# A change to a kernel

A Trainium2 kernel in Tile for eight cores. Each change is traced through the code before it is run; then its result is given, and at the end why.

## The inputs

From the reference program:

~~~python
kernel_name = 'mk_vit_tower_cls_d1_tok_img256_84b0ac'
~~~

The reference program's inputs, by name, type and shape, before any split over the cores:

~~~text
x: bfloat16 [16, 512, 512, 1]
cls_tok: bfloat16 [1, 1, 256]
L0_tok_pos_emb: bfloat16 [4096, 64]
L0_tok_dense_w: bfloat16 [256, 256]
L0_tok_dense_b: bfloat16 [256]
L0_attn_W_Q: bfloat16 [256, 256]
L0_attn_W_K: bfloat16 [256, 256]
L0_attn_W_V: bfloat16 [256, 256]
L0_ffn_router_w: bfloat16 [8, 256]
L0_ffn_w1: bfloat16 [8, 256, 256]
L0_ffn_b1: bfloat16 [8, 256]
L0_ffn_w2: bfloat16 [8, 256, 256]
L0_ffn_b2: bfloat16 [8, 256]
~~~

## The kernel

This version passes the check below.

~~~python
import numpy as np
import ml_dtypes
import concourse.bass as bass
from concourse import mybir
from concourse.replica_groups import get_cc_xor_peer_info
F32 = mybir.dt.float32
BF = mybir.dt.bfloat16
ALU = mybir.AluOpType
ACT = mybir.ActivationFunctionType
AX = mybir.AxisListType
S = 1025
D = 256
NI = 2
NE = 8
GAMMA = 0.96875
def input_shard_spec():
    return {"x": (("core_a", "core_b", "hbm"), None, None, None)}
def _tables():
    inv = 1.0 / 10000.0 ** (np.arange(0, D, 2, dtype=np.float64) / D)
    n = np.arange(S, dtype=np.float64)
    ang = n[None, :] * inv[:, None]
    gq = GAMMA ** (n - 512.0)
    gk = GAMMA ** (512.0 - n)
    c, s = np.cos(ang), np.sin(ang)
    t = np.stack([c * gq, s * gq, c * gk, s * gk], axis=1)
    return t.astype(np.float32).astype(ml_dtypes.bfloat16)
def _indicator():
    r = np.zeros((2, 256), np.float32)
    r[0, 1:] = 1.0
    r[1, 0] = 1.0
    return r.astype(ml_dtypes.bfloat16)
def kernel(tc, ins, outs):
    nc = tc.nc
    out = outs[0]
    x = ins["x"]
    bf = ml_dtypes.bfloat16
    tab_d = nc.inline_tensor(_tables(), name="ropetab")
    ident_d = nc.inline_tensor(np.eye(128, dtype=np.float32).astype(bf), name="ident")
    caus_d = nc.inline_tensor(np.triu(np.ones((128, 128), np.float32)).astype(bf), name="causal")
    ind_d = nc.inline_tensor(_indicator(), name="indic")
    land = [nc.dram_tensor(f"land{s}", [7, n, D], BF, kind="Internal")
            for s, n in enumerate((512, 512, 512, 256, 128, 128, 2))]
    with (
        tc.collective(replica_groups=[list(range(8))], shared_outs=[ld[:] for ld in land], sems=7) as cc,
        tc.sbuf_pool(name="per", bufs=1) as per,
        tc.sbuf_pool(name="wk", bufs=2) as wk,
        tc.psum_pool(name="ps", bufs=1) as pp,
    ):
        NB = {"g": 2, "mh": 2, "acc": 4}
        def ps(shape=None, dt=F32, tag="g"):
            return pp.tile(shape or [128, 512], dt, name="ps_" + tag, tag=tag, bufs=NB[tag])
        XI = [per.tile([128, 2048], BF, name=f"XI{i}") for i in range(NI)]
        PI = per.tile([128, 64, 32], BF, name="PI")
        Wd = per.tile([128, 2, D], BF, name="Wd")
        def load_x(i, eng):
            xv = x[i, :, :, 0].rearrange("(gh q r) w -> q gh (r w)", q=4, r=4)
            eng.dma_start(out=XI[i][:], in_=xv)
        def load_pos(q, eng):
            pv = ins["L0_tok_pos_emb"][:, :].rearrange("(gh eh ew) (qh r) -> eh qh gh ew r", gh=32, eh=2, qh=2)
            eng.dma_start(out=PI[32 * q:32 * q + 32], in_=pv[q // 2, q % 2])
        BC = per.tile([2, D], BF, name="BC")
        nc.gpsimd.dma_start(out=BC[0:1], in_=ins["L0_tok_dense_b"][:].unsqueeze(0))
        nc.gpsimd.dma_start(out=BC[1:2], in_=ins["cls_tok"][0])
        ind = per.tile([2, 256], BF, name="indt")
        nc.gpsimd.dma_start(out=ind[:], in_=ind_d[:, :])
        load_x(0, nc.sync)
        load_pos(0, nc.scalar)
        load_pos(1, nc.sync)
        load_pos(2, nc.scalar)
        load_pos(3, nc.sync)
        wdv = ins["L0_tok_dense_w"][:, :].rearrange("(q h w) n -> h q w n", q=4, h=2)
        for h in range(2):
            nc.gpsimd.dma_start(out=Wd[:, h], in_=wdv[h])
        ident = per.tile([128, 128], BF, name="identt")
        nc.scalar.dma_start(out=ident[:], in_=ident_d[:, :])
        Wqkv = []
        for nm in ("Q", "K", "V"):
            w = per.tile([128, 2, D], BF, name=f"W{nm}")
            nc.scalar.dma_start(out=w[:], in_=ins[f"L0_attn_W_{nm}"][:, :].rearrange("(k p) n -> p k n", p=128))
            Wqkv.append(w)
        WQ, WK, WV = Wqkv
        load_x(1, nc.sync)
        tab = per.tile([128, 4, S], BF, name="tab")
        nc.sync.dma_start(out=tab[:, :, 0:512], in_=tab_d[:, :, 0:512])
        caus = per.tile([128, 128], BF, name="caust")
        nc.gpsimd.dma_start(out=caus[:], in_=caus_d[:, :])
        RB = per.tile([16, D], BF, name="RB")
        nc.gpsimd.dma_start(out=RB[0:8], in_=ins["L0_ffn_router_w"][:, :])
        nc.gpsimd.dma_start(out=RB[8:16], in_=ins["L0_ffn_b1"][:, :])
        B2 = per.tile([NE, D], BF, name="B2")
        nc.gpsimd.dma_start(out=B2[:], in_=ins["L0_ffn_b2"][:, :])
        nc.sync.dma_start(out=tab[:, :, 512:S], in_=tab_d[:, :, 512:S])
        W1 = per.tile([128, NE, 2, D], BF, name="W1")
        W2 = per.tile([128, NE, 2, D], BF, name="W2")
        nc.sync.dma_start(out=W1[:], in_=ins["L0_ffn_w1"][:, :, :].rearrange("e (k p) n -> p e k n", p=128))
        nc.sync.dma_start(out=W2[:], in_=ins["L0_ffn_w2"][:, :, :].rearrange("e (k p) n -> p e k n", p=128))
        PT = [per.tile([128, 2, S], BF, name=f"PT{i}") for i in range(NI)]
        KT = [per.tile([128, 2, 1024], BF, name=f"KT{i}") for i in range(NI)]
        V = [per.tile([128, 8, D], BF, name=f"V{i}") for i in range(NI)]
        rwT = per.tile([128, 2, NE], BF, name="rwT")
        b1T = per.tile([128, 2, NE], F32, name="b1T")
        L = per.tile([128, NI, 9, 2], BF, name="L")
        nc.gpsimd.memset(L[:], 0.0)
        for i in range(NI):
            nc.gpsimd.memset(PT[i][:, :, 0:1], 0.0)
        nhalf = per.tile([128, 1], F32, name="nhalf")
        nc.vector.memset(nhalf[:], -0.5)
        pre = per.tile([128, 1], F32, name="pre")
        wz = per.tile([128, 512], BF, name="wz")
        nc.vector.memset(wz[:], 0.0)
        def warm(n, rhs):
            for _ in range(n):
                p = ps(tag="mh")
                nc.tensor.matmul(p[:], wz[:, 0:128], rhs, start=True, stop=True)
        def tokenize(i):
            for h in range(2):
                xv = XI[i][:, 1024 * h:1024 * h + 1024]
                x4 = xv.rearrange("p (y e c) -> p y e c", y=2, c=8)
                nc.vector.tensor_tensor(
                    x4, x4, PI[:, :, 16 * h:16 * h + 16].rearrange("p e (y c) -> p y e c", y=2), ALU.add)
                nc.vector.transpose(
                    PT[i][:, h, 1:S].rearrange("p (gh gw) -> p gw gh", gw=32),
                    xv.rearrange("p (y g w) -> p g y w", y=2, w=16))
        def ln_stats(hs, rows, tag):
            n = len(hs)
            st = wk.tile([128, n, 6], F32, name="st" + tag)
            mv = wk.tile([128, n, 2], F32, name="mv" + tag)
            rs = wk.tile([128, n], F32, name="rs" + tag)
            for a, h in enumerate(hs):
                nc.vector.bn_stats(st[:rows, a], h)
            for a in range(n):
                nc.vector.bn_aggr(mv[:rows, a], st[:rows, a])
            nb = wk.tile([128, n], F32, name="nb" + tag)
            nc.vector.tensor_scalar(rs[:rows], mv[:rows, :, 1], 1e-5, None, ALU.add)
            nc.vector.tensor_scalar(nb[:rows], mv[:rows, :, 0], -1.0, None, ALU.mult)
            nc.gpsimd.tensor_tensor(rs[:rows], rs[:rows], nhalf[:rows].to_broadcast([rows, n]), ALU.pow)
            nc.gpsimd.tensor_tensor(nb[:rows], nb[:rows], rs[:rows], ALU.mult)
            return mv, rs, nb
        def rope(q, dst, ti, tcol, n):
            C = tab[:, 2 * ti, tcol].unsqueeze(1).to_broadcast([128, 2, n])
            Sn = tab[:, 2 * ti + 1, tcol].unsqueeze(1).to_broadcast([128, 2, n])
            m1 = wk.tile([128, 2, 512], BF, name="m1")
            m2 = wk.tile([128, 2, 512], BF, name="m2")
            nc.vector.tensor_tensor(m1[:, :, :n], q, C, ALU.mult)
            nc.vector.tensor_tensor(m2[:, :, :n], q, Sn, ALU.mult)
            nc.vector.tensor_tensor(dst[:, 0], m1[:, 0, :n], m2[:, 1, :n], ALU.subtract)
            nc.vector.tensor_tensor(dst[:, 1], m1[:, 1, :n], m2[:, 0, :n], ALU.add)
        def gates(lgp, rows, n, tag):
            g = lambda nm, dt=F32, w=NE: wk.tile([128, n, w], dt, name=nm + tag)[:rows]
            lg, tp, d, e, f, z = g("lg"), g("tp"), g("gd"), g("ge"), g("gf"), g("gz", w=2)
            cw = g("cw", BF)
            nc.vector.tensor_copy(lg, lgp)
            for a in range(n):
                nc.vector.max(tp[:, a], lg[:, a])
            bc = [rows, n, NE]
            nc.vector.tensor_tensor(d, tp[:, :, 0:1].to_broadcast(bc), lg, ALU.subtract)
            nc.scalar.activation(d, d, ACT.Tanh, scale=0.5)
            nc.vector.tensor_tensor(f, lg, tp[:, :, 1:2].to_broadcast(bc), ALU.is_ge)
            nc.vector.tensor_scalar(e, d, 1.0, None, ALU.add)
            nc.vector.reciprocal(e, e)
            nc.vector.tensor_scalar(d, d, -1.0, 1.0, ALU.mult, ALU.add)
            nc.vector.tensor_tensor(e, e, d, ALU.mult)
            nc.vector.tensor_reduce(z[:, :, 0:1], e, AX.X, ALU.add)
            nc.vector.tensor_tensor(e, e, f, ALU.mult)
            nc.vector.tensor_reduce(z[:, :, 1:2], e, AX.X, ALU.add)
            nc.vector.scalar_tensor_tensor(z[:, :, 1:2], z[:, :, 0:1], 1e-12, z[:, :, 1:2], ALU.mult, ALU.max)
            nc.vector.reciprocal(z[:, :, 1:2], z[:, :, 1:2])
            nc.vector.tensor_tensor(cw, e, z[:, :, 1:2].to_broadcast(bc), ALU.mult)
            return cw
        def gate_bcast(cw, rows, n, blk, cbw, cbname):
            p = ps([NE, 512], BF)
            for a in range(n):
                nc.tensor.transpose(p[:, rows * a:rows * a + rows], cw[:, a], ident[:rows, :rows])
            w = n * rows
            ct = wk.tile([NE, cbw], BF, name="ct" + cbname)
            nc.vector.tensor_copy(ct[:, :w], p[:, :w])
            cb = wk.tile([128, NE, cbw], BF, name="cb" + cbname)
            dd = nc.dram_tensor(f"ctd{blk}", [NE, w], BF, kind="Internal")
            nc.sync.dma_start(out=dd[:, :], in_=ct[:, :w])
            nc.sync.dma_start(out=cb[:, :, :w], in_=dd[:, :].partition_broadcast(128))
            return ct, cb
        class Block:
            def __init__(self, b):
                self.b, (self.i, self.g) = b, divmod(b, 2)
            def p0(self):
                i, g = self.i, self.g
                self.H = [ps([128, 2, D], tag="acc") for _ in range(2)]
                for a in range(4):
                    j = 4 * g + a
                    o = self.H[a // 2][:, a % 2]
                    nc.tensor.matmul(o, ind[:, 128 * (j > 0):128 * (j > 0) + 128], BC[:],
                                     start=a % 2 == 0, stop=False, skip_group_check=True)
                    for k in range(2):
                        nc.tensor.matmul(o, PT[i][:, k, 128 * j:128 * j + 128], Wd[:, k],
                                         start=False, stop=k == 1, skip_group_check=True)
                self.hs = [self.H[a // 2][:, a % 2] for a in range(4)]
                self.xn = wk.tile([128, 4, D], BF, name="xn")
                self.ln = [ln_stats(self.hs[2 * h:2 * h + 2], 128, f"a{h}") for h in range(2)]
            def p0n(self):
                for h in range(2):
                    mv, rs, nb = self.ln[h]
                    for c in range(2):
                        a = 2 * h + c
                        nc.scalar.activation(self.xn[:, a], self.hs[a], ACT.Identity,
                                             bias=nb[:, c:c + 1], scale=rs[:, c:c + 1])
            def _transpose(self, src, name):
                dst = wk.tile([128, 2, 512], BF, name=name)
                for h in range(2):
                    p = ps([128, 2, 256], BF)
                    for c in range(2):
                        a = 2 * h + c
                        for k in range(2):
                            nc.tensor.transpose(p[:, k, 128 * c:128 * c + 128],
                                                src[:, a, 128 * k:128 * k + 128], ident[:])
                    nc.scalar.copy(dst[:, :, 256 * h:256 * h + 256], p[:])
                return dst
            def p1(self):
                self.X = self._transpose(self.xn, "X1T")
            def _qk(self, w, dst, ti):
                q = wk.tile([128, 2, 512], BF, name="qraw")
                for hh in range(2):
                    p = ps()
                    for k in range(2):
                        nc.tensor.matmul(p[:], w[:, k].rearrange("p (i two) -> p two i", two=2)[:, hh],
                                         self.X[:, k], start=k == 0, stop=k == 1)
                    nc.scalar.copy(q[:, hh], p[:])
                rope(q[:], dst, ti, slice(512 * self.g, 512 * self.g + 512), 512)
            def p2(self):
                self.Q = wk.tile([128, 2, 512], BF, name="QT")
                self._qk(WQ, self.Q, 0)
            def p3(self):
                self._qk(WK, KT[self.i][:, :, 512 * self.g:512 * self.g + 512], 1)
            def p4(self):
                for h in range(2):
                    p = ps([128, 2, D])
                    for a in range(2):
                        c = 128 * (2 * h + a)
                        for k in range(2):
                            nc.tensor.matmul(p[:, a], self.X[:, k, c:c + 128], WV[:, k],
                                             start=k == 0, stop=k == 1)
                    j = 4 * self.g + 2 * h
                    nc.scalar.copy(V[self.i][:, j:j + 2], p[:])
            def p5(self, part):
                g = self.g
                if part == 0:
                    self.ST = wk.tile([128, 8, 512], BF, name="ST", bufs=1)
                js = [[0, 1], [2, 3]][part] if g == 0 else [[0, 1, 2, 3], [4, 5, 6, 7]][part]
                for j in js:
                    o = max(0, 128 * (j - 4 * g))
                    p = ps()
                    for k in range(2):
                        nc.tensor.matmul(p[:, o:512], KT[self.i][:, k, 128 * j:128 * j + 128],
                                         self.Q[:, k, o:512], start=k == 0, stop=k == 1)
                    if j >= 4 * g:
                        nc.vector.tensor_tensor(self.ST[:, j, o:o + 128], p[:, o:o + 128], caus[:], ALU.mult)
                        o += 128
                    if o < 512:
                        nc.scalar.copy(self.ST[:, j, o:512], p[:, o:512])
            def p6(self):
                for a in range(4):
                    last = 4 * self.g + a
                    for j in range(last + 1):
                        nc.tensor.matmul(self.hs[a], self.ST[:, j, 128 * a:128 * a + 128], V[self.i][:, j],
                                         start=False, stop=j == last, skip_group_check=True)
                self.tn = wk.tile([128, 4, D], BF, name="tn")
                self.HT = wk.tile([128, 4, D], F32, name="HT")
                self.ln = [ln_stats(self.hs[2 * h:2 * h + 2], 128, f"b{h}") for h in range(2)]
                for h in range(2):
                    mv, rs, nb = self.ln[h]
                    for c in range(2):
                        a = 2 * h + c
                        nc.vector.tensor_scalar(self.tn[:, a], self.hs[a], mv[:, c, 0:1], rs[:, c:c + 1],
                                                ALU.subtract, ALU.mult)
            def p6h(self):
                for h in range(2):
                    mv, rs, nb = self.ln[h]
                    s1 = wk.tile([128, 2], F32, name=f"s1{h}")
                    nc.gpsimd.tensor_scalar(s1[:], rs[:], 1.0, None, ALU.add)
                    for c in range(2):
                        a = 2 * h + c
                        nc.scalar.activation(self.HT[:, a], self.hs[a], ACT.Identity,
                                             bias=nb[:, c:c + 1], scale=s1[:, c:c + 1])
            def p7(self):
                self.T2 = self._transpose(self.tn, "T2")
            def p8(self):
                p = ps([128, 4, NE])
                for a in range(4):
                    for k in range(2):
                        nc.tensor.matmul(p[:, a], self.T2[:, k, 128 * a:128 * a + 128], rwT[:, k],
                                         start=k == 0, stop=k == 1)
                self.cw = gates(p[:], 128, 4, "m")
            def p9(self):
                self.ct, self.cb = gate_bcast(self.cw, 128, 4, self.b, 512, "m")
            def g1(self, e, ts=range(4)):
                if e == 0:
                    self.hT = [None] * NE
                lo, n = 128 * ts[0], 128 * len(ts)
                self.hT[e] = hT = wk.tile([128, 2, 512], BF, name="hT", bufs=4)
                for f in range(2):
                    p = ps(tag="mh")
                    for k in range(2):
                        nc.tensor.matmul(p[:, :n], W1[:, e, k, 128 * f:128 * f + 128], self.T2[:, k, lo:lo + n],
                                         start=k == 0, stop=k == 1)
                    nc.scalar.activation(hT[:, f, :n], p[:, :n], ACT.Gelu, bias=b1T[:, f, e:e + 1])
                nc.vector.tensor_tensor(hT[:, :, :n], hT[:, :, :n],
                                        self.cb[:, e, lo:lo + n].unsqueeze(1).to_broadcast([128, 2, n]), ALU.mult)
            def g2(self, e, ts=range(4)):
                if e == 0:
                    self.Y = {}
                    for a in ts:
                        if a % 2 == 0:
                            y = ps([128, 2, D], tag="acc")
                        self.Y[a] = y[:, a % 2]
                        nc.tensor.matmul(self.Y[a], self.ct[:, 128 * a:128 * a + 128], B2[:],
                                         start=a % 2 == 0, stop=False, skip_group_check=True)
                for a in ts:
                    c = 128 * (a - ts[0])
                    for f in range(2):
                        nc.tensor.matmul(self.Y[a], self.hT[e][:, f, c:c + 128],
                                         W2[:, e, f], start=False, stop=(e == 7 and f == 1),
                                         skip_group_check=True)
            def fin(self, ts, slot):
                n = len(ts)
                og = wk.tile([128, 4, D], BF, name="og")[:, :n]
                for c, a in enumerate(ts):
                    nc.vector.tensor_tensor(og[:, c], self.HT[:, a], self.Y[a], ALU.add)
                i, s0 = self.i, 512 * self.g + 128 * ts[0]
                sl = slice(s0, s0 + 128 * n)
                nc.sync.dma_start(out=out[i, sl, :].rearrange("(a p) d -> p a d", p=128), in_=og)
                ld = land[slot]
                deliver(slot, lambda r: ld[r - 1].rearrange("(a p) d -> p a d", p=128), og, ld[:],
                        lambda: nc.gpsimd.dma_start(
                            out=out[:, sl, :].rearrange("(r two) s d -> two r (s d)", two=2)[i, 1:],
                            in_=ld[:].rearrange("r s d -> r (s d)")))
        def deliver(s, dst, src, landing, store):
            for arm in tc.SwitchCoreId([mybir.EngineType.Pool], n=128):
                r = arm.logical % 8
                if r:
                    info = get_cc_xor_peer_info(arm.logical, r, node_id_4=arm.node_id_4)
                    cc.remote_dma(dst(r), src, remote_sem=cc.sems[s], pid=info.peer_pid,
                                  routing_id=info.peer_routing_id, dma_engine_mask=info.peer_dma_mask)
                else:
                    if s == 0:
                        cc.wait_entry_barrier(synchronizes=[ld[:] for ld in land])
                    inc = sum(get_cc_xor_peer_info(arm.logical + q, q, node_id_4=arm.node_id_4)
                              .peer_dma_mask.bit_count() for q in range(1, 8))
                    cc.wait_inc(cc.sems[s], inc, acquire=[landing])
                    store()
        class Last:
            def t0(self):
                pt = per.tile([128, 2, 2], BF, name="PT16")
                for i in range(NI):
                    nc.gpsimd.tensor_copy(pt[:, :, i:i + 1], PT[i][:, :, 1024:1025])
                p = ps([2, D])
                nc.tensor.matmul(p[:], ind[:, 128:130], BC[:], start=True, stop=False)
                for k in range(2):
                    nc.tensor.matmul(p[:], pt[:, k], Wd[:, k], start=False, stop=k == 1)
                self.H = per.tile([2, D], F32, name="H16")
                nc.scalar.copy(self.H[:], p[:])
                mv, rs, _ = ln_stats([self.H[:]], 2, "c")
                self.xn = per.tile([2, D], BF, name="xn16")
                nc.vector.tensor_scalar(self.xn[:], self.H[:], mv[:2, 0, 0:1], rs[:2, 0:1], ALU.subtract, ALU.mult)
            def _transpose(self, src, name):
                p = ps([128, 2, 2], BF)
                for k in range(2):
                    nc.tensor.transpose(p[:, k], src[:, 128 * k:128 * k + 128], ident[:2, :2])
                dst = per.tile([128, 2, 2], BF, name=name)
                nc.vector.tensor_copy(dst[:], p[:])
                return dst
            def t1(self):
                self.X = self._transpose(self.xn, "X16")
            def t2(self):
                p = ps([128, 2, 2, 2])
                for ti, w in enumerate((WQ, WK)):
                    for hh in range(2):
                        for k in range(2):
                            nc.tensor.matmul(p[:, ti, hh], w[:, k].rearrange("p (i two) -> p two i", two=2)[:, hh],
                                             self.X[:, k], start=k == 0, stop=k == 1)
                qr = per.tile([128, 2, 2, 2], BF, name="qr16")
                nc.vector.tensor_copy(qr[:], p[:])
                self.Q = per.tile([128, 2, 2], BF, name="Q16")
                self.K = per.tile([128, 2, 2], BF, name="K16")
                for ti, dst in enumerate((self.Q, self.K)):
                    C = tab[:, 2 * ti, 1024:1025].unsqueeze(1).to_broadcast([128, 2, 2])
                    Sn = tab[:, 2 * ti + 1, 1024:1025].unsqueeze(1).to_broadcast([128, 2, 2])
                    m1 = per.tile([128, 2, 2], BF, name=f"m1s{ti}")
                    m2 = per.tile([128, 2, 2], BF, name=f"m2s{ti}")
                    nc.vector.tensor_tensor(m1[:], qr[:, ti], C, ALU.mult)
                    nc.vector.tensor_tensor(m2[:], qr[:, ti], Sn, ALU.mult)
                    nc.vector.tensor_tensor(dst[:, 0], m1[:, 0], m2[:, 1], ALU.subtract)
                    nc.vector.tensor_tensor(dst[:, 1], m1[:, 1], m2[:, 0], ALU.add)
                p = ps([1, 2, D])
                for i in range(NI):
                    for k in range(2):
                        nc.tensor.matmul(p[:, i], self.X[:, k, i:i + 1], WV[:, k], start=k == 0, stop=k == 1)
                self.V = per.tile([1, 2, D], BF, name="V16")
                nc.scalar.copy(self.V[:], p[:])
            def t3(self):
                p = ps([128, NI, 9])
                for i in range(NI):
                    for j in range(8):
                        for k in range(2):
                            nc.tensor.matmul(p[:, i, j:j + 1], KT[i][:, k, 128 * j:128 * j + 128],
                                             self.Q[:, k, i:i + 1], start=k == 0, stop=k == 1)
                    for k in range(2):
                        nc.tensor.matmul(p[:1, i, 8:9], self.K[:, k, i:i + 1],
                                         self.Q[:, k, i:i + 1], start=k == 0, stop=k == 1)
                for i in range(NI):
                    nc.vector.tensor_copy(L[:, i, 0:8, i], p[:, i, 0:8])
                    nc.vector.tensor_copy(L[0:1, i, 8:9, i], p[0:1, i, 8:9])
            def t4(self):
                p = ps([2, D])
                seq = [(L[:, i, j], V[i][:, j]) for i in range(NI) for j in range(8)]
                seq += [(L[0:1, i, 8], self.V[:, i]) for i in range(NI)]
                for a, (l, r) in enumerate(seq):
                    nc.tensor.matmul(p[:], l, r, start=a == 0, stop=a == len(seq) - 1)
                nc.vector.tensor_tensor(self.H[:], self.H[:], p[:], ALU.add)
                mv, rs, _ = ln_stats([self.H[:]], 2, "d")
                self.tn = per.tile([2, D], BF, name="tn16")
                nc.vector.tensor_scalar(self.tn[:], self.H[:], mv[:2, 0, 0:1], rs[:2, 0:1], ALU.subtract, ALU.mult)
                nc.gpsimd.tensor_tensor(self.H[:], self.H[:], self.tn[:], ALU.add)
            def t5(self):
                self.T2 = self._transpose(self.tn, "T16")
            def t6(self):
                p = ps([2, 1, NE])
                for k in range(2):
                    nc.tensor.matmul(p[:, 0], self.T2[:, k], rwT[:, k], start=k == 0, stop=k == 1)
                self.cw = gates(p[:], 2, 1, "s")
            def t7(self):
                self.ct, self.cb = gate_bcast(self.cw, 2, 1, 4, 2, "s")
            def t8(self):
                p = ps([128, NE, 2, 2])
                for e in range(NE):
                    for f in range(2):
                        for k in range(2):
                            nc.tensor.matmul(p[:, e, f], W1[:, e, k, 128 * f:128 * f + 128], self.T2[:, k],
                                             start=k == 0, stop=k == 1)
                h = per.tile([128, NE, 2, 2], F32, name="h16")
                self.h = per.tile([128, NE, 2, 2], BF, name="h16b")
                nc.vector.tensor_tensor(h[:], p[:], b1T[:].rearrange("p f e -> p e f").unsqueeze(3).to_broadcast([128, NE, 2, 2]),
                                        ALU.add)
                nc.scalar.activation(self.h[:], h[:], ACT.Gelu)
                nc.vector.tensor_tensor(self.h[:], self.h[:],
                                        self.cb[:].unsqueeze(2).to_broadcast([128, NE, 2, 2]), ALU.mult)
            def t9(self):
                p = ps([2, D])
                nc.tensor.matmul(p[:], self.ct[:], B2[:], start=True, stop=False)
                for e in range(NE):
                    for f in range(2):
                        nc.tensor.matmul(p[:], self.h[:, e, f], W2[:, e, f], start=False, stop=(e == 7 and f == 1))
                og = per.tile([2, D], BF, name="og16")
                nc.vector.tensor_tensor(og[:], self.H[:], p[:], ALU.add)
                nc.sync.dma_start(out=out[0:2, 1024, :], in_=og[:])
                deliver(6, lambda r: land[6][r - 1], og[:], land[6][:],
                        lambda: nc.gpsimd.dma_start(
                            out=out[:, 1024, :].rearrange("(r two) d -> r two d", two=2)[1:],
                            in_=land[6][:]))
        B = [Block(b) for b in range(4)]
        T = Last()
        head = tc.manual_schedule(engines={mybir.EngineType.PE, mybir.EngineType.DVE,
                                           mybir.EngineType.Activation, mybir.EngineType.Pool})
        with head:
            nc.scalar.activation(pre[:], nhalf[:], ACT.Gelu)
            warm(34, wz[:])
            tokenize(0)
            B[0].p0()
            B[0].p0n()
            B[1].p0()
            tokenize(1)
            warm(8, PT[0][:, 1, 0:512])
            B[0].p1()
            warm(3, B[0].xn[:, 2:4].rearrange("p a d -> p (a d)"))
            B[0].p2()
            B[0].p3()
            B[0].p4()
            warm(3, B[0].X[:, 0])
            B[1].p0n()
            B[0].p5(0)
            B[0].p5(1)
            B[1].p1()
            B[0].p6()
            warm(2, B[0].X[:, 0])
            B[1].p2()
            warm(2, B[0].X[:, 0])
            pr = ps([128, 2, 16], BF)
            for k in range(2):
                nc.tensor.transpose(pr[:, k, :], RB[:, 128 * k:128 * k + 128], ident[:16, :16])
            nc.vector.tensor_copy(rwT[:], pr[:, :, 0:8])
            nc.vector.tensor_copy(b1T[:], pr[:, :, 8:16])
            B[0].p7()
            B[0].p8()
            B[0].p6h()
            B[1].p3()
            B[1].p4()
            B[0].p9()
        def phase(b, pieces, ts=range(4)):
            for e in range(NE):
                B[b].g1(e, ts)
                if e:
                    B[b].g2(e - 1, ts)
                for f in pieces[e]:
                    f()
            B[b].g2(NE - 1, ts)
        none = [[]] * NE
        phase(0, [[lambda: B[1].p5(0)], [lambda: B[1].p5(1), T.t0], [B[1].p6, B[1].p6h], [T.t1], [B[1].p7, T.t2],
                  [B[2].p0, B[2].p0n, B[1].p8], [B[1].p9, B[2].p1], [B[2].p2, B[2].p3]])
        B[0].fin(range(4), 0)
        B[2].p4()
        phase(1, [[lambda: B[2].p5(0)], [lambda: B[2].p5(1)], [B[2].p6, B[2].p6h], [], [B[2].p7], [B[3].p0, B[3].p0n, B[2].p8],
                  [B[2].p9, B[3].p1], [B[3].p2, B[3].p3]])
        B[1].fin(range(4), 1)
        B[3].p4()
        phase(2, [[lambda: B[3].p5(0)], [lambda: B[3].p5(1)], [B[3].p6, B[3].p6h, T.t3], [T.t4], [B[3].p7, B[3].p8, T.t5],
                  [B[3].p9, T.t6], [T.t7], []])
        B[2].fin(range(4), 2)
        phase(3, [[], [T.t8], [T.t9], [], [], [], [], []], range(2))
        B[3].fin(range(2), 3)
        phase(3, none, range(2, 4))
        B[3].fin([2], 4)
        B[3].fin([3], 5)
~~~

## The check

Each version is built for the chip and then run in the instruction-level simulator with its race detector on. The run must end, and the outputs must be finite and agree with the reference within bounds. A version can fail by a data race, a semaphore race, a deadlock, NaN or inf, wrong values, a read of memory that it has not written, or a refusal by the build. The simulator fills memory that was never written with NaN and refuses most reads of bytes that still belong to an earlier tile. Tile gives a tile its slot at its first write; tiles of one tag take their slots in the order in which the code first writes them, while other ready work may be reordered; a deadlock over slots is found when the kernel is built.

## Change 1, to the kernel above

~~~diff
--- before.py
+++ after.py
@@ -13,6 +13,10 @@
 NI = 2
 NE = 8
 GAMMA = 0.96875
+CAP = 384
+OV = 1024 - CAP
+NM = NE * CAP
+NS = NE * 1024
 def input_shard_spec():
     return {"x": (("core_a", "core_b", "hbm"), None, None, None)}
 def _tables():
@@ -38,6 +42,10 @@
     ident_d = nc.inline_tensor(np.eye(128, dtype=np.float32).astype(bf), name="ident")
     caus_d = nc.inline_tensor(np.triu(np.ones((128, 128), np.float32)).astype(bf), name="causal")
     ind_d = nc.inline_tensor(_indicator(), name="indic")
+    stri_d = nc.inline_tensor(np.triu(np.ones((128, 128), np.float32), 1).astype(bf), name="stri")
+    iota_d = nc.inline_tensor(np.tile(np.arange(8, dtype=np.float32), (128, 1)), name="iota")
+    xs_d = nc.dram_tensor("xslots", [NS, D], BF, kind="Internal")
+    ys_d = nc.dram_tensor("yslots", [NS, D], BF, kind="Internal")
     land = [nc.dram_tensor(f"land{s}", [7, n, D], BF, kind="Internal")
             for s, n in enumerate((512, 512, 512, 256, 128, 128, 2))]
     with (
@@ -94,6 +102,18 @@
         W2 = per.tile([128, NE, 2, D], BF, name="W2")
         nc.sync.dma_start(out=W1[:], in_=ins["L0_ffn_w1"][:, :, :].rearrange("e (k p) n -> p e k n", p=128))
         nc.sync.dma_start(out=W2[:], in_=ins["L0_ffn_w2"][:, :, :].rearrange("e (k p) n -> p e k n", p=128))
+        stri = per.tile([128, 128], BF, name="strit")
+        nc.sync.dma_start(out=stri[:], in_=stri_d[:, :])
+        iota = per.tile([128, NE], F32, name="iotat")
+        nc.sync.dma_start(out=iota[:], in_=iota_d[:, :])
+        B2B = per.tile([128, NE, D], BF, name="B2B")
+        nc.sync.dma_start(out=B2B[:], in_=ins["L0_ffn_b2"][:, :].partition_broadcast(128))
+        ones = per.tile([128, 128], BF, name="ones")
+        nc.vector.memset(ones[:], 1.0)
+        zt = per.tile([128, D], BF, name="zt")
+        nc.vector.memset(zt[:], 0.0)
+        nc.sync.dma_start(out=xs_d[:, :].rearrange("(k p) d -> p k d", p=128),
+                          in_=zt[:].unsqueeze(1).to_broadcast([128, NS // 128, D]))
         PT = [per.tile([128, 2, S], BF, name=f"PT{i}") for i in range(NI)]
         KT = [per.tile([128, 2, 1024], BF, name=f"KT{i}") for i in range(NI)]
         V = [per.tile([128, 8, D], BF, name=f"V{i}") for i in range(NI)]
@@ -174,7 +194,7 @@
             w = n * rows
             ct = wk.tile([NE, cbw], BF, name="ct" + cbname)
             nc.vector.tensor_copy(ct[:, :w], p[:, :w])
-            cb = wk.tile([128, NE, cbw], BF, name="cb" + cbname)
+            cb = wk.tile([128, NE, cbw], BF, name="cb" + cbname, bufs=1)
             dd = nc.dram_tensor(f"ctd{blk}", [NE, w], BF, kind="Internal")
             nc.sync.dma_start(out=dd[:, :], in_=ct[:, :w])
             nc.sync.dma_start(out=cb[:, :, :w], in_=dd[:, :].partition_broadcast(128))
@@ -182,6 +202,7 @@
         class Block:
             def __init__(self, b):
                 self.b, (self.i, self.g) = b, divmod(b, 2)
+                self.rx = {}
             def p0(self):
                 i, g = self.i, self.g
                 self.H = [ps([128, 2, D], tag="acc") for _ in range(2)]
@@ -262,8 +283,8 @@
                     for j in range(last + 1):
                         nc.tensor.matmul(self.hs[a], self.ST[:, j, 128 * a:128 * a + 128], V[self.i][:, j],
                                          start=False, stop=j == last, skip_group_check=True)
-                self.tn = wk.tile([128, 4, D], BF, name="tn")
-                self.HT = wk.tile([128, 4, D], F32, name="HT")
+                self.tn = wk.tile([128, 4, D], BF, name="tn", bufs=4)
+                self.HT = wk.tile([128, 4, D], F32, name="HT", bufs=4)
                 self.ln = [ln_stats(self.hs[2 * h:2 * h + 2], 128, f"b{h}") for h in range(2)]
                 for h in range(2):
                     mv, rs, nb = self.ln[h]
@@ -288,7 +309,10 @@
                     for k in range(2):
                         nc.tensor.matmul(p[:, a], self.T2[:, k, 128 * a:128 * a + 128], rwT[:, k],
                                          start=k == 0, stop=k == 1)
-                self.cw = gates(p[:], 128, 4, "m")
+                if self.i == 1:
+                    R.route(p[:], self.g)
+                else:
+                    self.cw = gates(p[:], 128, 4, "m")
             def p9(self):
                 self.ct, self.cb = gate_bcast(self.cw, 128, 4, self.b, 512, "m")
             def g1(self, e, ts=range(4)):
@@ -321,31 +345,177 @@
                                          skip_group_check=True)
             def fin(self, ts, slot):
                 n = len(ts)
-                og = wk.tile([128, 4, D], BF, name="og")[:, :n]
+                og = wk.tile([128, 4, D], BF, name="og", bufs=3)[:, :n]
                 for c, a in enumerate(ts):
                     nc.vector.tensor_tensor(og[:, c], self.HT[:, a], self.Y[a], ALU.add)
+                self.emit(og, ts, slot)
+            def emit(self, og, ts, slot):
+                n = len(ts)
                 i, s0 = self.i, 512 * self.g + 128 * ts[0]
                 sl = slice(s0, s0 + 128 * n)
                 nc.sync.dma_start(out=out[i, sl, :].rearrange("(a p) d -> p a d", p=128), in_=og)
                 ld = land[slot]
-                deliver(slot, lambda r: ld[r - 1].rearrange("(a p) d -> p a d", p=128), og, ld[:],
-                        lambda: nc.gpsimd.dma_start(
-                            out=out[:, sl, :].rearrange("(r two) s d -> two r (s d)", two=2)[i, 1:],
-                            in_=ld[:].rearrange("r s d -> r (s d)")))
-        def deliver(s, dst, src, landing, store):
+                send(slot, lambda r: ld[r - 1].rearrange("(a p) d -> p a d", p=128), og)
+                self.rx[slot] = lambda: recv(slot, lambda: nc.gpsimd.dma_start(
+                    out=out[:, sl, :].rearrange("(r two) s d -> two r (s d)", two=2)[i, 1:],
+                    in_=ld[:].rearrange("r s d -> r (s d)")))
+        def send(s, dst, src):
             for arm in tc.SwitchCoreId([mybir.EngineType.Pool], n=128):
                 r = arm.logical % 8
                 if r:
                     info = get_cc_xor_peer_info(arm.logical, r, node_id_4=arm.node_id_4)
                     cc.remote_dma(dst(r), src, remote_sem=cc.sems[s], pid=info.peer_pid,
                                   routing_id=info.peer_routing_id, dma_engine_mask=info.peer_dma_mask)
-                else:
-                    if s == 0:
+        first = []
+        def recv(s, store):
+            for arm in tc.SwitchCoreId([mybir.EngineType.Pool], n=128):
+                if arm.logical % 8 == 0:
+                    if not first:
                         cc.wait_entry_barrier(synchronizes=[ld[:] for ld in land])
                     inc = sum(get_cc_xor_peer_info(arm.logical + q, q, node_id_4=arm.node_id_4)
                               .peer_dma_mask.bit_count() for q in range(1, 8))
-                    cc.wait_inc(cc.sems[s], inc, acquire=[landing])
+                    cc.wait_inc(cc.sems[s], inc, acquire=[land[s][:]])
                     store()
+            first.append(s)
+        class Sparse:
+            def __init__(self):
+                tl = lambda nm, sh=(8, NE), dt=F32: per.tile([128, *sh], dt, name="r_" + nm)
+                self.lg, self.tp = tl("lg"), tl("tp")
+                self.ix = tl("ix", dt=mybir.dt.uint32)
+                self.M = tl("M", dt=BF)
+                self.slot = tl("slot", (8, 2), mybir.dt.uint32)
+                self.w = tl("w", (8, 2))
+                self.yg = [None] * 8
+            def route(self, p, g):
+                sl = slice(4 * g, 4 * g + 4)
+                bc = [128, 4, NE]
+                tl = lambda nm, sh=(4, NE), dt=F32: wk.tile([128, *sh], dt, name="q_" + nm)
+                lg, tp, ix, M = self.lg[:, sl], self.tp[:, sl], self.ix[:, sl], self.M[:, sl]
+                nc.vector.tensor_copy(lg, p)
+                for t in range(4):
+                    nc.vector.max(tp[:, t], lg[:, t])
+                for t in range(4):
+                    nc.vector.max_index(ix[:, t], tp[:, t], lg[:, t])
+                idf = tl("idf", (4, 2))
+                nc.vector.tensor_copy(idf[:], ix[:, :, 0:2])
+                m = [tl("m0"), tl("m1")]
+                for c in range(2):
+                    nc.vector.tensor_tensor(m[c][:], iota[:].unsqueeze(1).to_broadcast(bc),
+                                            idf[:, :, c:c + 1].to_broadcast(bc), ALU.is_equal)
+                nc.vector.tensor_tensor(M, m[0][:], m[1][:], ALU.add)
+                pre_p = ps([128, 4, NE])
+                nc.tensor.matmul(pre_p[:], stri[:], M, start=True, stop=False, skip_group_check=True)
+                for d in range(1, 4 * g + 4):
+                    t0 = max(4 * g, d)
+                    nc.tensor.matmul(pre_p[:, t0 - 4 * g:], ones[:], self.M[:, t0 - d:4 * g + 4 - d],
+                                     start=False, stop=d == 4 * g + 3, skip_group_check=True)
+                r = tl("r", (4, 2))
+                for c in range(2):
+                    nc.vector.tensor_tensor(m[c][:], m[c][:], pre_p[:], ALU.mult)
+                    nc.vector.tensor_reduce(r[:, :, c:c + 1], m[c][:], AX.X, ALU.add)
+                t1, t2 = tl("t1", (4, 2)), tl("t2", (4, 2))
+                nc.vector.tensor_scalar(t2[:], idf[:], float(OV - CAP), float(NM - CAP), ALU.mult, ALU.add)
+                nc.vector.scalar_tensor_tensor(t1[:], idf[:], float(CAP), r[:], ALU.mult, ALU.add)
+                nc.vector.scalar_tensor_tensor(t2[:], r[:], float(CAP), t2[:], ALU.is_ge, ALU.mult)
+                nc.vector.tensor_tensor(self.slot[:, sl], t1[:], t2[:], ALU.add)
+            def weights(self, g):
+                sl = slice(4 * g, 4 * g + 4)
+                tp, w = self.tp[:, sl], self.w[:, sl]
+                tl = lambda nm, sh=(4, NE), dt=F32: wk.tile([128, *sh], dt, name="q_" + nm)
+                d, e, z = tl("d"), tl("e"), tl("z", (4, 2))
+                nc.vector.tensor_tensor(d[:], tp[:, :, 0:1].to_broadcast([128, 4, NE]), tp, ALU.subtract)
+                nc.scalar.activation(d[:], d[:], ACT.Tanh, scale=0.5)
+                nc.vector.tensor_scalar(e[:], d[:], 1.0, None, ALU.add)
+                nc.vector.reciprocal(e[:], e[:])
+                nc.vector.tensor_scalar(d[:], d[:], -1.0, 1.0, ALU.mult, ALU.add)
+                nc.vector.tensor_tensor(e[:], e[:], d[:], ALU.mult)
+                nc.vector.tensor_reduce(z[:, :, 0:1], e[:], AX.X, ALU.add)
+                nc.vector.tensor_tensor(z[:, :, 1:2], e[:, :, 0:1], e[:, :, 1:2], ALU.add)
+                nc.vector.scalar_tensor_tensor(z[:, :, 1:2], z[:, :, 0:1], 1e-12, z[:, :, 1:2], ALU.mult, ALU.max)
+                nc.vector.reciprocal(z[:, :, 1:2], z[:, :, 1:2])
+                nc.vector.tensor_tensor(w, e[:, :, 0:2], z[:, :, 1:2].to_broadcast([128, 4, 2]), ALU.mult)
+            def count(self):
+                p = ps([128, NE])
+                for t in range(8):
+                    nc.tensor.matmul(p[:], ones[:], self.M[:, t], start=t == 0, stop=t == 7)
+                f = per.tile([128, 1], F32, name="cmax")
+                nc.vector.tensor_reduce(f[:], p[:], AX.X, ALU.max)
+                self.full = per.tile([128, 1], mybir.dt.int32, name="cfull")
+                nc.vector.tensor_copy(self.full[:], f[:])
+            def scatter(self, ts):
+                for t in ts:
+                    for c in range(2):
+                        i = nc.gpsimd.indirect_dma_start(
+                            out=xs_d[:, :], out_offset=bass.IndirectOffsetOnAxis(ap=self.slot[:, t, c:c + 1], axis=0),
+                            in_=B[2 + t // 4].tn[:, t % 4], in_offset=None)
+                        i = getattr(i, "ins", i)
+                        tc.declare_no_dep(i, group="scatter", reason="distinct rows")
+                        tc.add_to_no_dep_group("scatter", i)
+            def load(self, s0, n):
+                xs = wk.tile([128, 3, D], BF, name="xs", bufs=8)
+                nc.sync.dma_start(out=xs[:, :n], in_=xs_d[s0:s0 + 128 * n, :].rearrange("(a p) d -> p a d", p=128))
+                return xs
+            def x1(self, e, xs, n):
+                p = ps([128, 2, 384], BF)
+                for c in range(n):
+                    for k in range(2):
+                        nc.tensor.transpose(p[:, k, 128 * c:128 * c + 128], xs[:, c, 128 * k:128 * k + 128], ident[:])
+                xT = wk.tile([128, 2, 384], BF, name="xT")
+                w = 128 * n
+                nc.vector.tensor_copy(xT[:, :, :w], p[:, :, :w])
+                hT = wk.tile([128, 2, 384], BF, name="hS", bufs=3)
+                for f in range(2):
+                    ph = ps(tag="mh")
+                    for k in range(2):
+                        nc.tensor.matmul(ph[:, :w], W1[:, e, k, 128 * f:128 * f + 128], xT[:, k, :w],
+                                         start=k == 0, stop=k == 1)
+                    nc.scalar.activation(hT[:, f, :w], ph[:, :w], ACT.Gelu, bias=b1T[:, f, e:e + 1])
+                return hT
+            def x2(self, e, hT, s0, n):
+                y = wk.tile([128, 3, D], BF, name="ysb", bufs=3)
+                for c0 in range(0, n, 2):
+                    m = min(2, n - c0)
+                    py = ps([128, 2, D], tag="acc")
+                    for c in range(m):
+                        for f in range(2):
+                            nc.tensor.matmul(py[:, c], hT[:, f, 128 * (c0 + c):128 * (c0 + c) + 128], W2[:, e, f],
+                                             start=f == 0, stop=f == 1)
+                    nc.vector.tensor_tensor(y[:, c0:c0 + m], py[:, :m],
+                                            B2B[:, e].unsqueeze(1).to_broadcast([128, m, D]), ALU.add)
+                nc.sync.dma_start(out=ys_d[s0:s0 + 128 * n, :].rearrange("(a p) d -> p a d", p=128), in_=y[:, :n])
+            def loads(self):
+                self.xs = [self.load(CAP * e, 3) for e in range(NE)]
+                self.hT = [None] * NE
+            def step(self, e):
+                if e < NE:
+                    self.hT[e] = self.x1(e, self.xs[e], 3)
+                if e:
+                    self.x2(e - 1, self.hT[e - 1], CAP * (e - 1), 3)
+            def overflow(self):
+                v = nc.values_load(self.full[0:1, 0:1], min_val=0, max_val=1024)
+                with tc.If(v > CAP):
+                    for e in range(NE):
+                        for c in range(0, OV // 128, 3):
+                            n = min(3, OV // 128 - c)
+                            s0 = NM + OV * e + 128 * c
+                            xs = self.load(s0, n)
+                            self.x2(e, self.x1(e, xs, n), s0, n)
+            def gather(self, ts):
+                for t in ts:
+                    self.yg[t] = yg = wk.tile([128, 2, D], BF, name="yg", bufs=8)
+                    for c in range(2):
+                        nc.gpsimd.indirect_dma_start(
+                            out=yg[:, c], out_offset=None, in_=ys_d[:, :],
+                            in_offset=bass.IndirectOffsetOnAxis(ap=self.slot[:, t, c:c + 1], axis=0))
+            def combine(self, ts, slot):
+                b = B[2 + ts[0] // 4]
+                og = wk.tile([128, 4, D], BF, name="og", bufs=3)[:, :len(ts)]
+                for c, t in enumerate(ts):
+                    acc = wk.tile([128, D], F32, name="yacc")
+                    yg = self.yg[t]
+                    nc.vector.scalar_tensor_tensor(acc[:], yg[:, 0], self.w[:, t, 0:1], b.HT[:, t % 4], ALU.mult, ALU.add)
+                    nc.vector.scalar_tensor_tensor(og[:, c], yg[:, 1], self.w[:, t, 1:2], acc[:], ALU.mult, ALU.add)
+                b.emit(og, [t % 4 for t in ts], slot)
         class Last:
             def t0(self):
                 pt = per.tile([128, 2, 2], BF, name="PT16")
@@ -451,12 +621,12 @@
                 og = per.tile([2, D], BF, name="og16")
                 nc.vector.tensor_tensor(og[:], self.H[:], p[:], ALU.add)
                 nc.sync.dma_start(out=out[0:2, 1024, :], in_=og[:])
-                deliver(6, lambda r: land[6][r - 1], og[:], land[6][:],
-                        lambda: nc.gpsimd.dma_start(
-                            out=out[:, 1024, :].rearrange("(r two) d -> r two d", two=2)[1:],
-                            in_=land[6][:]))
+                send(6, lambda r: land[6][r - 1], og[:])
+                self.rx = lambda: recv(6, lambda: nc.gpsimd.dma_start(
+                    out=out[:, 1024, :].rearrange("(r two) d -> r two d", two=2)[1:], in_=land[6][:]))
         B = [Block(b) for b in range(4)]
         T = Last()
+        R = Sparse()
         head = tc.manual_schedule(engines={mybir.EngineType.PE, mybir.EngineType.DVE,
                                            mybir.EngineType.Activation, mybir.EngineType.Pool})
         with head:
@@ -465,7 +635,6 @@
             tokenize(0)
             B[0].p0()
             B[0].p0n()
-            B[1].p0()
             tokenize(1)
             warm(8, PT[0][:, 1, 0:512])
             B[0].p1()
@@ -473,14 +642,15 @@
             B[0].p2()
             B[0].p3()
             B[0].p4()
+            B[2].p0()
             warm(3, B[0].X[:, 0])
-            B[1].p0n()
+            B[2].p0n()
             B[0].p5(0)
             B[0].p5(1)
-            B[1].p1()
+            B[2].p1()
             B[0].p6()
             warm(2, B[0].X[:, 0])
-            B[1].p2()
+            B[2].p2()
             warm(2, B[0].X[:, 0])
             pr = ps([128, 2, 16], BF)
             for k in range(2):
@@ -490,31 +660,70 @@
             B[0].p7()
             B[0].p8()
             B[0].p6h()
+            B[2].p3()
+            B[2].p4()
+            B[0].p9()
+        def phase(b, pieces, es=range(NE)):
+            for e in es:
+                B[b].g1(e)
+                if e:
+                    B[b].g2(e - 1)
+                for f in pieces.get(e, []):
+                    f()
+            if es[-1] == NE - 1:
+                B[b].g2(NE - 1)
+        def X(e):
+            return lambda: R.step(e)
+        with tc.manual_schedule(engines={mybir.EngineType.Pool}):
+            phase(0, {0: [lambda: B[2].p5(0)], 1: [lambda: B[2].p5(1), T.t0], 2: [B[2].p6, B[2].p6h], 3: [T.t1],
+                      4: [B[2].p7, T.t2], 5: [B[3].p0, B[3].p0n, B[2].p8],
+                      6: [B[3].p1, lambda: R.scatter(range(4)), lambda: R.weights(0)], 7: [B[3].p2, B[3].p3]})
+            B[0].fin(range(4), 0)
+            B[1].p0()
+            B[3].p4()
+            B[1].p0n()
+            B[3].p5(0)
+            B[3].p5(1)
+            B[1].p1()
+            B[3].p6()
+            B[1].p2()
             B[1].p3()
+            B[3].p7()
+            B[3].p8()
             B[1].p4()
-            B[0].p9()
-        def phase(b, pieces, ts=range(4)):
-            for e in range(NE):
-                B[b].g1(e, ts)
-                if e:
-                    B[b].g2(e - 1, ts)
-                for f in pieces[e]:
-                    f()
-            B[b].g2(NE - 1, ts)
-        none = [[]] * NE
-        phase(0, [[lambda: B[1].p5(0)], [lambda: B[1].p5(1), T.t0], [B[1].p6, B[1].p6h], [T.t1], [B[1].p7, T.t2],
-                  [B[2].p0, B[2].p0n, B[1].p8], [B[1].p9, B[2].p1], [B[2].p2, B[2].p3]])
-        B[0].fin(range(4), 0)
-        B[2].p4()
-        phase(1, [[lambda: B[2].p5(0)], [lambda: B[2].p5(1)], [B[2].p6, B[2].p6h], [], [B[2].p7], [B[3].p0, B[3].p0n, B[2].p8],
-                  [B[2].p9, B[3].p1], [B[3].p2, B[3].p3]])
-        B[1].fin(range(4), 1)
-        B[3].p4()
-        phase(2, [[lambda: B[3].p5(0)], [lambda: B[3].p5(1)], [B[3].p6, B[3].p6h, T.t3], [T.t4], [B[3].p7, B[3].p8, T.t5],
-                  [B[3].p9, T.t6], [T.t7], []])
-        B[2].fin(range(4), 2)
-        phase(3, [[], [T.t8], [T.t9], [], [], [], [], []], range(2))
-        B[3].fin(range(2), 3)
-        phase(3, none, range(2, 4))
-        B[3].fin([2], 4)
-        B[3].fin([3], 5)
+            B[1].p5(0)
+            B[1].p5(1)
+            B[1].p6()
+            R.scatter(range(4, 8))
+            R.loads()
+            B[3].p6h()
+            B[1].p7()
+            B[1].p8()
+            B[1].p9()
+            B[1].p6h()
+            R.count()
+            R.weights(1)
+            B[0].rx[0]()
+            phase(1, {0: [T.t3], 1: [T.t4], 2: [T.t5], 3: [T.t6, X(0)], 4: [X(1), X(2), T.t7]}, range(5))
+            phase(1, {5: [X(3), X(4)], 6: [X(5), X(6)]}, range(5, 7))
+            R.step(7)
+            R.step(8)
+            R.overflow()
+            R.gather(range(4))
+            phase(1, {7: []}, [7])
+            T.t8()
+            T.t9()
+            B[1].fin(range(4), 1)
+            R.gather(range(4, 6))
+            R.combine([0, 1, 2, 3], 2)
+            R.gather([6])
+            R.combine([4, 5], 3)
+            R.gather([7])
+            R.combine([6], 4)
+            R.combine([7], 5)
+            B[1].rx[1]()
+            T.rx()
+            B[2].rx[2]()
+            B[3].rx[3]()
+            B[3].rx[4]()
+            B[3].rx[5]()
~~~

### Trace

1. Hunks in order.
- Constants: CAP=384, OV=640, NM=3072, NS=8192.
- DRAM: `stri_d`, `iota_d`, `xs_d`, `ys_d` [8192,256].
- SBUF: `stri`, `iota`, `B2B`, `ones`, `zt`, and a zero fill of `xs_d`.
- Pool tags: `cb` to 1 buffer, `tn` and `HT` to 4, `og` to 3.
- `p8` sends blocks 2 and 3 to `R.route`.
- `deliver` is split into `send` and `recv`.
- New class `Sparse`: PSUM tags g, mh, acc; SBUF tags xs, xT, hS, ysb, yg, yacc, q_*; indirect DMAs; one `tc.If`.
- `Last.t9` uses `send`, with `rx` later.
- Head and phases are reordered to blocks 0, 2, 3, 1, with Pool in manual order.

2. Slot arithmetic. Is every slot distinct and in range? `t1 = 384e + r`. `t2 = (r >= 384)*(256e + 2688)`. For r=383, e=7 the slot is 3071. For r=384, e=0: 384+2688=3072=NM. For e=7, r=1023: 2688+1023+1792+2688=8191. Main rows are 384e..384e+383 and overflow rows 3072+640e and up, so rows are distinct if ranks are. The fp32 values are exact and convert to uint32 exactly.

3. Ranks. `stri` is triu(1), so `lhsT.T @ M` gives row i the count over k<i. For g=0, d=1..3 adds `M[:, 0:4-d]` to `pre_p[:, d:]`. For g=1, d=1: t0=4, M[3:7] goes to columns 0:4. At d=5: t0=5, M[0:3] goes to columns 1:4. At d=7: M[0:1] goes to column 3. Widths agree, and each tile receives every earlier tile once. The first matmul has `start=True` over all 32 columns and later ones add, matching the has_written rule of the Trainium skill's PSUM page. The stop flag covers only the last column, but `skip_group_check=True` is set, and that page allows a synchronised read in the middle of a group.

4. Routing values. `max` gives eight sorted values and `max_index` their indices; columns 0 and 1 are the top two. `idf` is their fp32 copy, and `is_equal` with `iota` builds both masks. `weights` uses (1-tanh)/(1+tanh), equal to exp(-d), over sorted `tp`, so `e[:, :, 0:2]` belongs to index columns 0 and 1. The floor 1e-12*Z is as in `gates`. Values agree with the dense form, with `b2` added once per expert row through `B2B` and weighted in `combine`.

5. Expert rows. `load(384*e, 3)` reads rows that are scattered or zero, since the zero fill spans k=64 blocks of 128 rows. `x1` transposes into [128,2,384] bf16, 1536 bytes, inside one bank. `ph[:, :384]` fits 512 fp32. In `x2` each column group closes at f=1 before the next `start=True` in that bank; clearing bits leaves data alone, so the earlier sum stays. A three-tile group uses two `py` tiles. `ys_d` rows 0..3071 are all written by `step(1)`..`step(8)`.

6. Can `gather` read an unwritten `ys_d` row? A slot at 3072 or above needs r>=384, hence an expert count above 384. `count` sums `M` over eight tiles with `ones`, takes the maximum, and `If(v > CAP)` then writes both pieces, 3 and 2 blocks, of every expert. The count never exceeds 1024, the stated `max_val`. No unwritten row can be indexed.

7. Is scatter ordering safe? The 16 indirect DMAs are declared mutually free of dependencies. The Trainium skill's DMA page demands unique indices within one DMA and a completion wait before dependent reads; step 2 gives uniqueness even across DMAs. The group covers scatters only, so the zero fill before and the loads after remain ordinary dependencies on `xs_d`. How the tracker stores several writers in such a group is not printed; a residual risk. The source `tn` has four buffers for four blocks, so it is never overwritten.

8. PSUM tag acc, four banks. B0.H 2 and B2.H 2; B0.p6h frees two before Y0. B3.p0 at e=5 follows B2.p6h at e=2. B1.p0 follows `B[0].fin`, which frees Y0. B3.p6h and B1.p6h precede phase 1. Y1 then holds two banks from e=1 until `B[1].fin`, while every `py` circulates in the other two. A strict ring would stall here, but slots come from a free pool, so each freed `py` bank serves the next.

9. Other tags in code order.
- X1T: B3 needs B0.X, last read in the head; B1 needs B2.X, last read by B2.p4 in the head.
- T2: B1.p7 needs B2.T2, last read by p8.
- ST, one buffer: 0, 2, 3, 1, each p6 before the next p5.
- `cbm`, one buffer: B1.p9 follows phase 0's last g1.
- Statistics tag b: at B1.p6 only B3's and B1's are live, and B2.p6h is past.
- hT: at most two live, of four. hS: two of three. xs: eight loads in eight. yg: eight in eight. og: `send` precedes the third successor.
Every wait points backward in code order, so Pool's manual order closes no cycle.

10. Operand availability after the reorder. `tokenize(1)` precedes B[2].p0. `rwT` is written in the head before B[0].p8. B[3].route reads `M[:, 0:4]` from B[2].p8. B[1].p3 and p4 precede B[1].p5 and p6. T.t3 comes in phase 1 after both halves of KT[0] and KT[1] exist; T.t4 likewise for V. Phase 1 split as 0..4, 5..6, 7 runs g2(4) at e=5, g2(6) at e=7, then g2(7), once each.

11. Collective. Peers send once per slot; core 0 waits `inc` on `cc.sems[s]` once per slot. `first` is appended after the arm loop, so each r=0 arm of the first call, `B[0].rx[0]`, gets the entry barrier. Each later rx follows the send of its own slot in Pool's order, and senders wait on no rx. No cross-core cycle and no shared semaphore.

12. Space. Bytes per partition, persistent:
- XI 8192, PI 4096, Wd/BC/ind 2048, ident and caus 512, QKV 3072, tab 8200, RB/B2 1024, W1/W2 16384.
- New constants 5152, PT 8200, KT/V 16384, small 1200, Last about 4500, routing 1024.
- Total about 79988.

Working:
- m1/m2 8192; xn, X1T, T2, qraw, QT 20480; ST 8192; tn 8192; HT 16384; hT 8192; og 6144; cb 8192; ct 2048.
- xs 12288; xT 3072; hS 4608; ysb 4608; yg 8192; yacc 2048; small about 5000.
- Total about 125900.

The sum is near 205900 against about 208 KiB usable, about 7 KB free. It fits.

13. Operand legality. GpSimd touches only SBUF and DRAM in the new code. Each DVE add takes at most one PSUM input, and PSUM writes come from PE alone. `combine` uses fp32 [128,1] scalars. Indirect DMAs go from the GpSimd queue, as the Trainium skill's DMA page requires.

14. Weighing. No step found a definite fault. The riskiest access is the unordered group of scatters into `xs_d`, closed by the distinct slots from `ALU.is_ge, ALU.mult` and the exclusive rank. Lesser risks are the `If` inside manual Pool order and the tracker's handling of the group. The forecast is a pass.

Verdict before the run: it passes the check (chance of passing: 73 in 100).

### Result

The version deadlocked.

~~~text
concourse.bass_interp.DeadlockException: Deadlock detected!
Tile ps_acc_2252 (needed by I-2230, BassTileConditionalBlock from kernel.py::496) is waiting for a slot of tag 'acc' of pool 'ps' (bufs=4); only 2 of that tag's slots are held (by ps_acc_1802, ps_acc_1805), but this control-flow block can't start until as many are free as its body uses.
If the tiles on a line above must be live at the same time, raise bufs= for their tag or give some of them another tag.
Core 0, ins I-2697, InstRegisterMove from kernel.py::507 deadlocked waiting for instruction I-2230, BassTileConditionalBlock from kernel.py::496 to start in instruction I-2697
Core 0, ins I-2698, InstDMACopy from kernel.py::507 deadlocked waiting for instruction I-2552, InstDMACopy from kernel.py::485 to complete in instruction I-2698
Core 0, ins I-2698, InstDMACopy from kernel.py::507 deadlocked waiting for instruction I-2346, InstDMACopy from kernel.py::485 to complete in instruction I-2698
Core 0, ins I-2698, InstDMACopy from kernel.py::507 deadlocked waiting for instruction
~~~

## Trying a fix

The message's first line says that the block `tc.If(v > CAP)` (I-2230) needs `acc` slots for `ps_acc_2252` while `ps_acc_1802` and `ps_acc_1805` hold two of four. Its body calls `x2` for 3 and 2 tiles per expert: 2+1 `py` tiles, 24 in all, so it likely asks for all four slots. The holders are likely block 1's two `Y` tiles, opened by `g2(0)` and read last in `B[1].fin`. The change places `R.overflow()` before `phase(1, {7: []}, [7])` and `fin`; the `mh` tiles of `g1(7)` also come after the body's. So block and release wait for each other; the line-507 instructions only wait behind the block. PSUM has no spare bank (2+2+4). The block must follow `fin`, and `R.gather(range(4))` must follow the block, since it reads `ys_d`.

~~~diff
--- before.py
+++ after.py
@@ -709,10 +709,10 @@
             R.step(7)
             R.step(8)
-            R.overflow()
-            R.gather(range(4))
             phase(1, {7: []}, [7])
             T.t8()
             T.t9()
             B[1].fin(range(4), 1)
+            R.overflow()
+            R.gather(range(4))
             R.gather(range(4, 6))
             R.combine([0, 1, 2, 3], 2)
~~~

After `fin`, `Y` has been read and no `g`, `mh` or `acc` tile is live, so the block can take every slot. Its other tags `xs`, `xT`, `hS` and `ysb` are drained by `R.step(8)`. No tile is added and space stays the same. Pool now issues two sends before the block, and they need nothing from it. The scatter group and the indirect rows have not been proved by a finished run, and they are the main remaining risk. Chance of passing: 77 in 100.

The patched version passed the check.

The run confirms that the block can start once `B[1].fin` comes before it; the patched version was not run on a chip. Whether the overflow body executed is not shown. The patch cures the fault by placing the block and the first gathers after expert 7, `T.t8`, `T.t9` and `B[1].fin` in code order. "The block must follow `fin`" is too strong: a body needing at most two `acc` slots could stay.

## Why change 1 failed

The deciding rule is in the message: a control-flow block starts only when as many slots of a tag are free as its body uses. How the 24 `py` tiles are counted is not printed; the refusal shows a need above two, likely all four slots. Before the change there was no `tc.If`, and the `SwitchCoreId` arms made no tiles, so this demand never arose.

On a chip. The build stops while the instructions are being ordered, so no program exists and nothing reaches a chip.

The trace in hindsight. Step 8 went wrong: "slots come from a free pool, so each freed `py` bank serves the next". It had found `Y1` holding two of four banks, but applied straight-line recycling to the conditional body without asking what an `If` needs before it starts.

Step 9's "Every wait points backward in code order" is false for the same reason: the block's wait for `acc` points forward to `B[1].fin`. Its "eight loads in eight" for `xs` also leaves out the 16 loads in `overflow`. Step 14 named the `If` as a lesser risk, but only for Pool order. The patched version's pass shows that nothing else in it failed the check on that input, which is not a proof of each other step.

To carry over. When a `tc.If` body allocates tiles, count per tag what the body uses against the slots still held when the block starts, and check whether their release comes after the block in code order. Slots can still be reused inside the body: the patched version's body makes 16 `xs` tiles for eight slots, and that version passed. The failing version shows that such reuse does not bring the number that must be free at the start down to the few tiles live at one time.
